# Layer-0 edge messages: the scalar-times-direction products move from the scalar engine to the vector engine

A Trainium2 kernel in raw Bass, reviewed for correctness before it was run.

## The reference

~~~python
import numpy as np
import jax
import jax.numpy as jnp
def _softmax(x, axis=-1):
    return jax.nn.softmax(x, axis=axis)
def _gelu(x):
    return jax.nn.gelu(x, approximate=True)
def _silu(x):
    return jax.nn.silu(x)
def _sigmoid(x):
    return jax.nn.sigmoid(x)
def _layernorm(x, axis=-1, eps=1e-05):
    m = jnp.mean(x, axis=axis, keepdims=True)
    v = jnp.var(x, axis=axis, keepdims=True)
    return (x - m) / jnp.sqrt(v + eps)
def _scatter_add(tgt, idx, src, axis=0):
    return tgt.at[idx].add(src)
def _segment_sum(src, seg, n):
    return jax.ops.segment_sum(src, seg, n)
kernel_name = 'mk_gnn_resnorm_d2_gnn_r8_30dd6c'
def setup_inputs(seed: int=0):
    np.random.seed(seed)
    _w = jnp.asarray
    def _rec_inputs():
        import jax
        import jax.numpy as jnp
        _gk = jax.random.key(seed)
        x = -0.000202 + 1 * jax.random.normal(jax.random.fold_in(_gk, 1), (6250, 128), jnp.float32)
        _s = jax.random.randint(jax.random.fold_in(_gk, 2), (50000,), 0, 6250, jnp.int32)
        _d = jax.random.randint(jax.random.fold_in(_gk, 3), (50000,), 0, 6250, jnp.int32)
        _loop = jnp.arange(6250, dtype=jnp.int32)
        src = jnp.concatenate([_s, _d, _loop])
        dst = jnp.concatenate([_d, _s, _loop])
        _o = jnp.argsort(dst, stable=True)
        src = src[_o]
        dst = dst[_o]
        edge_attr_3 = -0.000451519 + 1.00018 * jax.random.normal(jax.random.fold_in(_gk, 12), (106250, 3), jnp.float32)
        edge_type_4 = jax.random.randint(jax.random.fold_in(_gk, 14), (106250,), 0, 4, jnp.int32)
        edge_weight = jax.random.uniform(jax.random.fold_in(_gk, 15), (106250,), jnp.float32, 0.0, 0.999998)
        return (x, src, dst, edge_attr_3, edge_type_4, edge_weight)
    x, src, dst, edge_attr_3, edge_type_4, edge_weight = _rec_inputs()
    def _L0_gnn_setup():
        import jax, jax.numpy as jnp
        import numpy as np
        N = 6250
        E = 100000
        MUL = 32
        NB = 8
        R_MAX = 1.0
        AVG = 16.0
        SQ3 = 3.0 ** 0.5
        def _radial_embedding(r):
            x = jnp.clip(r / R_MAX, 0.0, 1.0)
            centers = jnp.arange(NB, dtype=jnp.float32) / (NB - 1)
            sigma = 1.0 / (NB - 1)
            emb = jnp.exp(-0.5 * ((x[:, None] - centers[None, :]) / sigma) ** 2)
            emb = emb * NB ** 0.5 * (r <= R_MAX).astype(jnp.float32)[:, None]
            return emb
        key = jax.random.key(seed)
        k = jax.random.split(key, 12)
        inp = {'node_feats': jax.random.normal(k[0], (N, 4 * MUL), dtype=jnp.float32), 'edge_vec': jax.random.normal(k[1], (E, 3), dtype=jnp.float32), 'edge_length': jax.random.uniform(k[2], (E,), dtype=jnp.float32), 'senders': jax.random.randint(k[3], (E,), 0, N, dtype=jnp.int32), 'receivers': jax.random.randint(k[4], (E,), 0, N, dtype=jnp.int32), 'num_nodes': N, 'W_up0': jax.random.normal(k[5], (MUL, MUL), dtype=jnp.float32), 'W_up1': jax.random.normal(k[6], (MUL, MUL), dtype=jnp.float32), 'mlp_w0': jax.random.normal(k[7], (NB, 64), dtype=jnp.float32) / NB ** 0.5, 'mlp_b0': jnp.zeros((64,), dtype=jnp.float32), 'mlp_w1': jax.random.normal(k[8], (64, 64), dtype=jnp.float32) / 8.0, 'mlp_b1': jnp.zeros((64,), dtype=jnp.float32), 'mlp_w2': jax.random.normal(k[9], (64, 4 * MUL), dtype=jnp.float32) / 8.0, 'mlp_b2': jnp.zeros((4 * MUL,), dtype=jnp.float32), 'W_out0': jax.random.normal(k[10], (2 * MUL, MUL), dtype=jnp.float32), 'W_out1': jax.random.normal(k[11], (2 * MUL, MUL), dtype=jnp.float32)}
        return inp
    _L0_gnn_all = _L0_gnn_setup()
    _L0_gnn_in = {k: v for k, v in _L0_gnn_all.items() if k in ('W_up0', 'W_up1', 'mlp_w0', 'mlp_b0', 'mlp_w1', 'mlp_b1', 'mlp_w2', 'mlp_b2', 'W_out0', 'W_out1')}
    del _L0_gnn_all
    def _L1_gnn_setup():
        import jax, jax.numpy as jnp
        import numpy as np
        N, E, H, T = (6250, 75000, 128, 4)
        LN_EPS = 1e-05
        key = jax.random.key(seed)
        ks = jax.random.split(key, 16)
        x = jax.random.normal(ks[0], (N, H), jnp.float32)
        edge_index = jax.random.randint(ks[1], (2, E), 0, N, dtype=jnp.int64)
        edge_type = jax.random.randint(ks[2], (E,), 0, T, dtype=jnp.int64)
        s1 = 1.0 / np.sqrt(2 * H).astype(np.float32)
        s2 = 1.0 / np.sqrt(H).astype(np.float32)
        W1 = jax.random.uniform(ks[3], (T, 2 * H, H), jnp.float32, -s1, s1)
        b1 = jax.random.uniform(ks[4], (T, H), jnp.float32, -s1, s1)
        W2 = jax.random.uniform(ks[5], (T, H, H), jnp.float32, -s2, s2)
        b2 = jax.random.uniform(ks[6], (T, H), jnp.float32, -s2, s2)
        attn_w = jax.random.uniform(ks[7], (T, 2 * H), jnp.float32, -s1, s1)
        attn_b = jax.random.uniform(ks[8], (T,), jnp.float32, -s1, s1)
        w_ih = jax.random.uniform(ks[9], (3 * H, H), jnp.float32, -s2, s2)
        w_hh = jax.random.uniform(ks[10], (3 * H, H), jnp.float32, -s2, s2)
        b_ih = jax.random.uniform(ks[11], (3 * H,), jnp.float32, -s2, s2)
        b_hh = jax.random.uniform(ks[12], (3 * H,), jnp.float32, -s2, s2)
        ln_gamma = jnp.ones((H,), jnp.float32)
        ln_beta = jnp.zeros((H,), jnp.float32)
        return dict(x=x, edge_index=edge_index, edge_type=edge_type, W1=W1, b1=b1, W2=W2, b2=b2, attn_w=attn_w, attn_b=attn_b, w_ih=w_ih, w_hh=w_hh, b_ih=b_ih, b_hh=b_hh, ln_gamma=ln_gamma, ln_beta=ln_beta)
    _L1_gnn_all = _L1_gnn_setup()
    _L1_gnn_in = {k: v for k, v in _L1_gnn_all.items() if k in ('W1', 'b1', 'W2', 'b2', 'attn_w', 'attn_b', 'w_ih', 'w_hh', 'b_ih', 'b_hh', 'ln_gamma', 'ln_beta')}
    del _L1_gnn_all
    return {'x': x, 'src': src, 'dst': dst, 'edge_attr_3': edge_attr_3, 'edge_type_4': edge_type_4, 'edge_weight': edge_weight, 'L0_gnn_W_up0': _L0_gnn_in['W_up0'], 'L0_gnn_W_up1': _L0_gnn_in['W_up1'], 'L0_gnn_mlp_w0': _L0_gnn_in['mlp_w0'], 'L0_gnn_mlp_b0': _L0_gnn_in['mlp_b0'], 'L0_gnn_mlp_w1': _L0_gnn_in['mlp_w1'], 'L0_gnn_mlp_b1': _L0_gnn_in['mlp_b1'], 'L0_gnn_mlp_w2': _L0_gnn_in['mlp_w2'], 'L0_gnn_mlp_b2': _L0_gnn_in['mlp_b2'], 'L0_gnn_W_out0': _L0_gnn_in['W_out0'], 'L0_gnn_W_out1': _L0_gnn_in['W_out1'], 'L1_gnn_W1': _L1_gnn_in['W1'], 'L1_gnn_b1': _L1_gnn_in['b1'], 'L1_gnn_W2': _L1_gnn_in['W2'], 'L1_gnn_b2': _L1_gnn_in['b2'], 'L1_gnn_attn_w': _L1_gnn_in['attn_w'], 'L1_gnn_attn_b': _L1_gnn_in['attn_b'], 'L1_gnn_w_ih': _L1_gnn_in['w_ih'], 'L1_gnn_w_hh': _L1_gnn_in['w_hh'], 'L1_gnn_b_ih': _L1_gnn_in['b_ih'], 'L1_gnn_b_hh': _L1_gnn_in['b_hh'], 'L1_gnn_ln_gamma': _L1_gnn_in['ln_gamma'], 'L1_gnn_ln_beta': _L1_gnn_in['ln_beta']}
def reference(x, src, dst, edge_attr_3, edge_type_4, edge_weight, L0_gnn_W_up0, L0_gnn_W_up1, L0_gnn_mlp_w0, L0_gnn_mlp_b0, L0_gnn_mlp_w1, L0_gnn_mlp_b1, L0_gnn_mlp_w2, L0_gnn_mlp_b2, L0_gnn_W_out0, L0_gnn_W_out1, L1_gnn_W1, L1_gnn_b1, L1_gnn_W2, L1_gnn_b2, L1_gnn_attn_w, L1_gnn_attn_b, L1_gnn_w_ih, L1_gnn_w_hh, L1_gnn_b_ih, L1_gnn_b_hh, L1_gnn_ln_gamma, L1_gnn_ln_beta):
    import jax
    import jax.numpy as jnp
    def _L0_gnn_ref(node_feats, edge_vec, edge_length, senders, receivers, num_nodes, W_up0, W_up1, mlp_w0, mlp_b0, mlp_w1, mlp_b1, mlp_w2, mlp_b2, W_out0, W_out1):
        import jax, jax.numpy as jnp
        import numpy as np
        N = 6250
        E = 100000
        MUL = 32
        NB = 8
        R_MAX = 1.0
        AVG = 16.0
        SQ3 = 3.0 ** 0.5
        def _radial_embedding(r):
            x = jnp.clip(r / R_MAX, 0.0, 1.0)
            centers = jnp.arange(NB, dtype=jnp.float32) / (NB - 1)
            sigma = 1.0 / (NB - 1)
            emb = jnp.exp(-0.5 * ((x[:, None] - centers[None, :]) / sigma) ** 2)
            emb = emb * NB ** 0.5 * (r <= R_MAX).astype(jnp.float32)[:, None]
            return emb
        f32 = jnp.float32
        rhat = edge_vec / (jnp.linalg.norm(edge_vec, axis=-1, keepdims=True) + 1e-12)
        Y1 = SQ3 * rhat
        emb = _radial_embedding(edge_length)
        h = jax.nn.silu(emb @ mlp_w0 + mlp_b0)
        h = jax.nn.silu(h @ mlp_w1 + mlp_b1)
        w = (h @ mlp_w2 + mlp_b2).reshape(-1, 4, MUL)
        s = node_feats[:, :MUL]
        v = node_feats[:, MUL:].reshape(-1, MUL, 3)
        xs = s @ W_up0 / f32(MUL) ** 0.5
        xv = jnp.einsum('nmc,mk->nkc', v, W_up1) / f32(MUL) ** 0.5
        ss = xs[senders]
        vv = xv[senders]
        m0 = w[:, 0] * ss
        m1 = w[:, 1][:, :, None] * ss[:, :, None] * Y1[:, None, :]
        m2 = w[:, 2][:, :, None] * vv
        m3 = w[:, 3] * (jnp.einsum('emc,ec->em', vv, Y1) / SQ3)
        mid_s = jnp.concatenate([m0, m3], axis=1)
        mid_v = jnp.concatenate([m1, m2], axis=1)
        msg_s = jax.ops.segment_sum(mid_s, receivers, num_segments=num_nodes)
        msg_v = jax.ops.segment_sum(mid_v, receivers, num_segments=num_nodes)
        out_s = msg_s @ W_out0 / f32(2 * MUL) ** 0.5
        out_v = jnp.einsum('nmc,mk->nkc', msg_v, W_out1) / f32(2 * MUL) ** 0.5
        out = jnp.concatenate([out_s, out_v.reshape(-1, 3 * MUL)], axis=1)
        return out / max(AVG, 1e-08)
    def _L1_gnn_ref(x, edge_index, edge_type, W1, b1, W2, b2, attn_w, attn_b, w_ih, w_hh, b_ih, b_hh, ln_gamma, ln_beta):
        import jax, jax.numpy as jnp
        import numpy as np
        N, E, H, T = (6250, 75000, 128, 4)
        LN_EPS = 1e-05
        src, dst = (edge_index[0], edge_index[1])
        msg_in = jnp.concatenate([x[src], x[dst]], axis=1)
        n_types = W1.shape[0]
        msgs = jnp.zeros((msg_in.shape[0], W1.shape[2]), x.dtype)
        for t in range(n_types):
            h = jax.nn.relu(msg_in @ W1[t] + b1[t])
            m = h @ W2[t] + b2[t]
            score = jax.nn.sigmoid(msg_in @ attn_w[t] + attn_b[t])
            m = m * score[:, None]
            msgs = msgs + jnp.where((edge_type == t)[:, None], m, 0.0)
        agg = jnp.zeros_like(x).at[dst].add(msgs)
        Hd = x.shape[1]
        gi = agg @ w_ih.T + b_ih
        gh = x @ w_hh.T + b_hh
        r = jax.nn.sigmoid(gi[:, :Hd] + gh[:, :Hd])
        z = jax.nn.sigmoid(gi[:, Hd:2 * Hd] + gh[:, Hd:2 * Hd])
        n = jnp.tanh(gi[:, 2 * Hd:] + r * gh[:, 2 * Hd:])
        x_new = (1.0 - z) * n + z * x
        x_new = x_new + x
        mu = jnp.mean(x_new, axis=-1, keepdims=True)
        var = jnp.mean(jnp.square(x_new - mu), axis=-1, keepdims=True)
        return (x_new - mu) * jax.lax.rsqrt(var + LN_EPS) * ln_gamma + ln_beta
    edge_index = jnp.stack([src, dst])
    x = _layernorm(x + _L0_gnn_ref(x, edge_attr_3, edge_weight, src, dst, 6250, L0_gnn_W_up0, L0_gnn_W_up1, L0_gnn_mlp_w0, L0_gnn_mlp_b0, L0_gnn_mlp_w1, L0_gnn_mlp_b1, L0_gnn_mlp_w2, L0_gnn_mlp_b2, L0_gnn_W_out0, L0_gnn_W_out1), axis=-1)
    x = _layernorm(x + _L1_gnn_ref(x, edge_index, edge_type_4, L1_gnn_W1, L1_gnn_b1, L1_gnn_W2, L1_gnn_b2, L1_gnn_attn_w, L1_gnn_attn_b, L1_gnn_w_ih, L1_gnn_w_hh, L1_gnn_b_ih, L1_gnn_b_hh, L1_gnn_ln_gamma, L1_gnn_ln_beta), axis=-1)
    return x
_drawn_inputs = setup_inputs
def setup_inputs(seed=0):
    import zlib
    import numpy as np
    out = dict(_drawn_inputs(seed))
    spreads = {'L0_gnn_mlp_b0': (0.0, 0.8),
     'L0_gnn_mlp_b1': (0.0, 0.57),
     'L0_gnn_mlp_b2': (0.0, 0.345),
     'L1_gnn_ln_gamma': (1.0, 0.2),
     'L1_gnn_ln_beta': (0.0, 0.1)}
    factors = {'L1_gnn_b1': 8.0,
     'L1_gnn_b2': 3.192,
     'L1_gnn_attn_w': 3.281,
     'L1_gnn_attn_b': 58.784,
     'L1_gnn_b_ih': 7.121,
     'L1_gnn_b_hh': 8.0}
    for name, (base, spread) in spreads.items():
        noise = np.random.default_rng([zlib.crc32(name.encode()), seed]).standard_normal(out[name].shape)
        drawn = base * np.exp(spread * noise) if base else spread * noise
        out[name] = jnp.asarray(drawn.astype(out[name].dtype))
    for name, factor in factors.items():
        out[name] = (out[name] * factor).astype(out[name].dtype)
    return out
~~~

## The kernel before

This version passed the check below.

Parts that the change does not touch are left out, as marked.

~~~python
import concourse.bass as bass
from concourse import mybir
from concourse.alu_op_type import AluOpType as ALU
from contextlib import ExitStack
P = 128
N = 6250
E = 106250
H = 128
MUL = 32
NB = 8
T = 4
WIN = 32
TPS = 8
PPS = TPS // 2
SLOTS = 4
LEADS = (17, 2), (5, 2)
STEPS = -(-E // (P * TPS))
TILES = STEPS * TPS
LTILES = TILES + 2 * TPS
NT = -(-N // P)
NP = NT * P
NACC = NP + 16
NACC0 = NP + P
GRP = 7
NG = NT // GRP
PW = H + 1
HID = 64
ECH = 16
SPC = STEPS // (ECH // 2)
HALF = P * TPS // 2
LN_EPS = 1e-5
OUT_OF_RANGE = 1024.0
UN = 2 * P
UNITS = 23
LAST = UN * UNITS
BOUND = (NT - 1) * P
CH = 3
CHUNKS = -(-NT // CH)
AHEAD = CHUNKS - 3 * SLOTS
END = NT - UN * UNITS // P
LAG = 3
LOOPS = STEPS // SLOTS
RAW_AT = 8, 14
RAWS = len(RAW_AT)
N_LATER = 29
FULL = -(-E // P) - (STEPS - 1) * TPS
FIRST_PART = 4
KEY_AT = 2 * TPS * P + PPS
ROWS = -(-(STEPS + 2) // 16) * 16
f32, bf16 = mybir.dt.float32, mybir.dt.bfloat16
i32, u32 = mybir.dt.int32, mybir.dt.uint32
ACT = mybir.ActivationFunctionType
AX = mybir.AxisListType
# ... lines 54 to 67 left out
class Mem:
    def __init__(self, nc, ctx):
        self.nc, self.ctx = nc, ctx
    def sb(self, name, shape, dt=f32):
        return self.ctx.enter_context(self.nc.sbuf_tensor(name, shape, dt))
    def ps(self, name, shape, dt=f32):
        return self.ctx.enter_context(self.nc.psum_tensor(name, shape, dt))
    def sem(self, name):
        return self.ctx.enter_context(self.nc.semaphore(name))
    def sems(self, name, n):
        return [self.sem(f"{name}{k}") for k in range(n)]
def build(nc, a, out):
    top = ExitStack()
    with top:
# ... lines 82 to 96 left out
        dram = dict(
            emb=nc.dram_tensor("emb_d", [2 * NB, (STEPS + 1) * HALF], f32).ap(),
            length=nc.dram_tensor("length_d", [3 * ECH, SPC * HALF], bf16).ap(),
            node0=nc.dram_tensor("node0_d", [NP, H], f32).ap(),
            p_idx=nc.dram_tensor("p_idx_d", [P, LTILES], u32).ap(),
            q_idx=nc.dram_tensor("q_idx_d", [P, LTILES], u32).ap(),
            key_row=nc.dram_tensor("key_row_d", [ROWS, TPS * P], bf16).ap(),
            x1=nc.dram_tensor("x1_d", [NP, H], f32).ap(),
            x1_t=nc.dram_tensor("x1_t_d", [P, CHUNKS * CH * P], f32).ap(),
            p_tab=nc.dram_tensor("p_tab_d", [NP * T, PW], f32).ap(),
            stage=nc.dram_tensor("stage_d", [P, RAWS, TPS * H], f32).ap(),
            q_tab=nc.dram_tensor("q_tab_d", [CHUNKS * CH * P * T, PW], f32).ap(),
# ... lines 109 to 210 left out
SPANS = [slice(lo * HALF, hi * HALF) for lo, hi in ((0, SPC // 2), (SPC // 2, SPC))]
# ... lines 212 to 220 left out
def prepare(nc, a, k, dram, w, mlp):
    with ExitStack() as ctx:
# ... lines 223 to 242 left out
        WIDE, QUARTER = P // ECH, TILES // 4
# ... lines 244 to 253 left out
        CENTRE, LENGTHS, MLP, NORM, INDICES, KEYS = 1, (2, 3, 4), 5, 6, 7, 8
# ... lines 255 to 259 left out
        XT, BANKS, OWN_TABS, WARM = GRP * P, 3, 5, 2
# ... lines 261 to 275 left out
        RAW_TURNED, RAW_ROWS = [NG + 1 + 2 * r for r in range(RAWS)], [NG + 2 + 2 * r for r in range(RAWS)]
        raw_in = m.sems("raw_in", RAWS)
        G_LANES, G_PART, G_IDENT, G_HIT = 2, 5, 7, 8
        SPLIT = 4 * P
# ... lines 280 to 298 left out
        with nc.Block(no_gpsimd_drain=True) as block:
# ... lines 300 to 538 left out
            def _(e):
# ... lines 540 to 582 left out
                widen(early + 1)
                def first(j):
                    e.matmul(mlp["ps_h"][:], w["w0"][:], emb[0:2 * NB, j * HALF:(j + 1) * HALF], start=True, stop=True)\
                        .then_inc(mlp["h1_mm"], 1)
                e.wait_ge(made, MLP)
                e.wait_ge(tab_ok, NG)
                e.wait_ge(exp_ok, 1)
                first(0)
                widen(early + 2)
                widen(early + 3)
# ... lines 593 to 595 left out
                layer0_third(e, w, mlp, 0, 1)
                first(1)
                widen(early + 5)
                layer0_second(e, w, mlp, 2)
                widen(early + 6)
                e.wait_ge(mlp["h2_ok"], 2)
                first(2)
def start_registers(e, tag):
    return [e.alloc_register(f"{tag}_start{p}") for p in range(PPS)]
# ... lines 605 to 607 left out
def gather_step(e, idx, table, buf, landed, h, tiles=range(TPS)):
    for t in tiles:
# ... lines 610 to 612 left out
        ).then_inc(landed[h], 16)
def gather_loop(e, idx, idx_in, table, buf, landed, used, gate, last_landed, paced, rate, ahead, start, lead, staged=()):
    slots = len(landed)
    def ready(i, h, lead):
        e.wait_ge(idx_in[h], i * 16 + 16)
        e.sem_inc(gate, 1)
        e.wait_ge(used, i * slots + (h + 1))
        e.sem_inc(gate, 1)
        if lead:
# ... lines 622 to 638 left out
    steps(at, start)
    steps(start, LOOPS - 1, lead)
    for h in range(slots):
        ready(LOOPS - 1, h, lead)
        if h < slots - 1:
            gather_step(e, idx, table, buf, landed, h)
# ... lines 645 to 655 left out
class Messages:
# ... lines 657 to 671 left out
    def w3_product(self, e, wt):
        return e.tensor_tensor(self.cols[1][:, :, 3, :], wt[:, :, 3, :], self.vy[:, :, 0, :], ALU.mult)
    def all_components(self, e, y):
        return e.tensor_tensor(self.cols[1][:, :, 0:3, :], spread(self.ws[:], 2, 3), spread(y, 3, MUL), ALU.mult)
    def by_component(self, e, tile, y):
        for c in range(3):
            last = e.activation(self.cols[1][:, tile, c, :], self.ws[:, tile, :], ACT.Copy, scale=y[:, c:c + 1])
# ... lines 679 to 681 left out
class Part(Messages):
    def __init__(self, whole, tiles):
        self.ws, self.vy = whole.ws[:, tiles], whole.vy[:, tiles]
        self.cols = [c[:, tiles] for c in whole.cols]
def edges0(nc, a, k, dram, w, later, v, mlp, left):
    with ExitStack() as ctx:
        m = Mem(nc, ctx)
        idx, gx, idx_in, landed = (w[n] for n in ("idx", "gx", "idx_in", "landed"))
        emb = m.sb("emb0", [2 * NB, 2, HALF])
        msgs = [Messages(m, str(h)) for h in range(2)]
        hot = m.sb("hot0", [P, 2, TPS, P])
        stats, mv, rstd = m.sb("stats0", [P, END, 6]), m.sb("mv0", [P, END, 2]), m.sb("rstd0", [P, END])
        row_of = m.sb("row_of", [3, 3])
        ps_h, ps_x, ps_w = (mlp[n] for n in ("ps_h", "ps_x", "ps_w"))
        ps_a = m.ps("ps_a", [P, 2, 4, P])
        emb_in, last_landed = m.sems("emb_in", 2), m.sem("last_landed")
        hit, n_hit, count_ok, count_in = m.sb("hits", [P, LTILES]), m.sb("n_hit", [P, 2]), m.sem("count_ok"), m.sem("count_in")
        h1_mm, h2_mm, h2_ok, w_mm = (mlp[n] for n in ("h1_mm", "h2_mm", "h2_ok", "w_mm"))
        gate = gate_x = k["gate"]
        used, half_ok, plain_ok, ws_ok, y_ok, own, sum_mm, acc_own = (
            m.sem(n) for n in ("used", "half_ok", "plain_ok", "ws_ok", "y_ok", "own0", "sum_mm", "acc_own"))
        later_ld, iota_ok, w_ok, w_own, sums_ok = (m.sem(n) for n in ("later_ld", "iota_ok", "w_ok", "w_own0",
                                                                                "sums_ok0"))
        o_mm, x_ld, x_used, own_x, var_ok, root_ok, x1_ok, t_mm, t_ok, p_mm, p_even, p_odd = (
            m.sem(n + "_0") for n in ("o_mm", "x_ld", "x_used", "own_x", "var_ok", "root_ok", "x1_ok",
                                      "t_mm", "t_ok", "p_mm", "p_even", "p_odd"))
        x1_st, xt_st, p_st, pad_st = (m.sem(n + "_0") for n in ("x1_st", "xt_st", "p_st", "pad_st"))
        IOTA, OWN_X, HW = 3, 3, 2 * PW
        y_ps = [ps_a[:, h, 2, 0:3 * TPS].rearrange("p (t c) -> p t c", c=3) for h in range(2)]
        n_ps = ps_a[0:1, 1, 2, P - 2:P]
        src_v = a["src"].bitcast(u32)
        x_g = a["x"].rearrange("(t p) f -> p t f", p=P)
        x1_g = dram["x1"].rearrange("(t p) f -> p t f", p=P)
        p_g = dram["p_tab"].rearrange("(t p y) f -> p t (y f)", p=P, y=T)
        acc = k["acc"][:, 0:2 * NACC0].rearrange("p (b n) -> p b n", b=2)
        UB = UN // P
        flat = "p t f -> p (t f)"
        w_bank = [[ps_w[:, h, 4 * b:4 * b + 4, :].rearrange(flat) for b in range(2)] for h in range(2)]
        unit_bank = [ps_x[:], w_bank[0][0], w_bank[0][1], ps_h[:]]
        ends = [w_bank[0][0], w_bank[0][1], ps_h[:], w_bank[1][0], w_bank[1][1], ps_a[:, 1].rearrange(flat)]
        TWO, ONE = slice(0, END - 1), slice(END - 1, END)
        parts = slice(0, FIRST_PART), slice(FIRST_PART, FULL)
        with nc.Block(no_gpsimd_drain=True) as block:
            @block.sync
            def _(e):
# ... lines 727 to 745 left out
                def store_x1_t(g):
                    e.wait_ge(t_ok, g + 1)
                    e.sem_inc(gate_x, 1)
                    e.dma_start(dram["x1_t"][:, bass.ds(g * UN, UN)], v["x1_t"]).then_inc(xt_st, 16)
                def steps(i, unit, before, last=False, idx_from=0):
                    for u in range(SLOTS):
                        if not last and u >= idx_from:
                            e.wait_ge(landed[u], i * (16 * TPS) + 16 * TPS)
                            load_idx(i * SLOTS + (u + SLOTS), u)
                        if not last:
                            load_emb(i * SLOTS + u, 1 - u % 2)
                        if before and u == 1:
                            store_tables(i - (LAG + 1))
                        if unit and u == 2:
                            if not last:
                                load_x(i - (LAG - 1))
                            store_x1(i - LAG)
# ... lines 763 to 787 left out
                steps(LAG, True, False)
                with e.Fori(LAG + 1, LOOPS - 1) as i:
                    steps(i, True, True)
                e.dma_start(v["x_in_e"], x_g[:, NT - END:NT, :]).then_inc(pad_st, 16)
                steps(LOOPS - 1, True, True, last=True)
                store_tables(UNITS - 1)
                def store_rows(part, tiles):
# ... lines 795 to 809 left out
                for h in range(2):
                    e.wait_ge(emb_in[h], 16 * (STEPS // 2 - 1))
                for s in (x1_st, xt_st, p_st):
                    e.wait_ge(s, 16 * (UNITS + 1))
                e.wait_ge(pad_st, 16 * (2 + END))
                left.run(e, "sync", flag)
            @block.gpsimd
            def _(e):
                e.wait_ge(idx_in[SLOTS - 1], 16)
                e.sem_inc(gate, 1)
                e.wait_ge(mlp["stage_st"][1], 16)
                e.sem_inc(gate, 1)
                gather_step(e, idx, dram["node0"], gx, landed, SLOTS - 1)
                gather_loop(e, idx, idx_in, dram["node0"], gx, landed, used, gate, last_landed, h2_mm, 1, 1, *LEADS[0],
                            staged=[(RAW_AT[r], dram["stage"][:, r, :], mlp["stage_st"][r], n) for r, n in ((0, 2), (1, 1))])
                left.run(e, "gpsimd", left.flag(e, "gpsimd"))
            @block.scalar
            def _(e):
                def components(j, h, tiles):
                    for t in tiles:
                        last = msgs[h].by_component(e, t, w["y"][:, bass.ds(j * TPS + t, 1), :]
                                                    .rearrange("p t c -> p (t c)"))
                    return last
                CLEAR = (T * NACC - v["end"]) // (LAG * SLOTS)
                assert CLEAR * LAG * SLOTS == T * NACC - v["end"]
                def clear_high(j):
                    e.wait_ge(mlp["emb_st"], 16 * ECH)
                    e.activation(k["acc"][:, bass.ds(j * CLEAR + v["end"], CLEAR)],
                                 k["zero"][:, 0:1].to_broadcast([P, CLEAR]), ACT.Copy)
                def copy_sums(g, added):
                    e.wait_ge(acc_own, added + 2)
                    e.wait_ge(o_mm, g + 1)
                    e.sem_inc(gate_x, 1)
                    e.activation(v["sums"], acc[:, :, bass.ds(g * UN, UN)], ACT.Copy).then_inc(sums_ok, 1)
                def clear_sums(g):
                    e.wait_ge(sums_ok, g + 1)
                    e.sem_inc(gate_x, 1)
                    e.activation(acc[:, :, bass.ds(g * UN, UN)], k["zero"][:].rearrange("p (b n) -> p b n", b=2),
                                 ACT.Copy)
                def root(value, tiles):
                    e.wait_ge(var_ok, value)
                    e.activation(rstd[:, tiles], rstd[:, tiles], ACT.Sqrt).then_inc(root_ok, 1)
                def nodes_t(g):
                    e.wait_ge(t_mm, g + 1)
                    e.wait_ge(xt_st, g * 16 + 16)
                    e.activation(v["x1_t"], ps_x[:, 0:UN], ACT.Copy).then_inc(t_ok, 1)
                def table_out(g, t, bank=ps_x[:]):
                    e.wait_ge(p_mm, g * 4 + (2 * t + 2))
                    if t == 0:
                        e.wait_ge(p_st, g * 16 + 16)
                    e.activation(v["p_buf"][:, t, HW:2 * HW], bank[:, 0:HW], ACT.Copy).then_inc(p_odd, 1)
                def steps(i, unit, before, last=False):
                    for u in range(SLOTS):
                        j, h = i * SLOTS + u, u % 2
                        if not last or u < SLOTS - 2:
                            e.wait_ge(ws_ok, j + 1)
                            components(j, h, range(0, TPS // 2))
                            layer0_silu(e, w, mlp, 1, j + 3)
                            components(j, h, range(TPS // 2, TPS)).then_inc(y_ok, 1)
                        if before and u == 0:
                            table_out(i - (LAG + 1), 1)
                        if unit and u == 2:
                            nodes_t(i - LAG)
                        if unit and u == 3 and not last:
                            table_out(i - LAG, 0)
                        if not last or u < SLOTS - 2:
                            layer0_silu(e, w, mlp, 2, j + 3)
                        if not unit:
                            clear_high(j)
                        if unit and u == 0:
                            copy_sums(i - LAG, i * SLOTS)
                        if unit and u == 1:
                            clear_sums(i - LAG)
                            e.preload_act_table(ACT.Sqrt)
                            root(i - (LAG - 1), slice(0, UB))
                            if not last:
                                e.preload_act_table(ACT.Silu)
                e.preload_act_table(ACT.Silu)
                e.wait_ge(mlp["row_st"], 16)
                low = KEY_AT + TPS * P // 2
                e.activation(k["acc"][:, 0:low], k["zero"][:, 0:1].to_broadcast([P, low]), ACT.Copy).then_inc(acc_own, 1)
                with e.Fori(0, LAG) as i:
                    steps(i, False, False)
                steps(LAG, True, False)
                with e.Fori(LAG + 1, LOOPS - 1) as i:
                    steps(i, True, True)
                steps(LOOPS - 1, True, True, last=True)
                def end_copy(part, tiles):
                    n = (tiles.stop - tiles.start) * P
# ... lines 899 to 915 left out
            def _(e):
                def first(h, emb_value):
                    e.wait_ge(emb_in[h], emb_value)
                    e.matmul(ps_h[:], w["w0"][:], emb[:, h, :], start=True, stop=True).then_inc(h1_mm, 1)
                def sums(h, b, tiles=slice(0, TPS)):
                    for t in range(tiles.start, tiles.stop):
                        last = e.matmul(ps_a[:, h, b, :], msgs[h].tile(t, b), hot[:, h, t, :], start=t == tiles.start,
# ... lines 923 to 952 left out
                def end_sums(added, part, tiles):
                    e.wait_ge(acc_own, added)
                    for t in range(tiles.start, tiles.stop):
                        last = node_sums(acc[:, :, LAST + t * P:LAST + (t + 1) * P], ps_a[:, 0, t - tiles.start, :])
# ... lines 957 to 965 left out
                def last_sums(part):
                    e.wait_ge(half_ok, STEPS + part)
                    e.wait_ge(acc_own, STEPS if part == 0 else STEPS + 2)
                    sums(1, 0, parts[part])
                def last_components(part):
                    e.wait_ge(plain_ok, STEPS + 1 + part)
                    sums(1, 1, parts[part]).then_inc(sum_mm, 1)
                def steps(i, unit, before, last=False):
                    for u in range(SLOTS - 1 if last else SLOTS):
                        j, h = i * SLOTS + u, u % 2
                        early_weights = last and u == SLOTS - 2
                        if early_weights:
                            e.wait_ge(plain_ok, j + 1)
                            layer0_third(e, w, mlp, 1 - h, j + 2)
                        e.wait_ge(half_ok, j + 1)
                        e.wait_ge(acc_own, j + 1)
                        sums(h, 0)
                        if not early_weights:
                            e.wait_ge(plain_ok, j + 1)
                            layer0_third(e, w, mlp, 1 - h, j + 2)
                        if before and u == 0:
                            table(i - (LAG + 1), 1, 1)
                        if unit and u == 2:
                            nodes_t(i - LAG)
                        if unit and u == 3:
                            table(i - LAG, 0, 1)
                        if not last or u < SLOTS - 2:
                            layer0_second(e, w, mlp, j + 3)
                        e.wait_ge(plain_ok, j + 2)
                        if not last or u < SLOTS - 2:
                            e.wait_ge(y_ok, j + 1)
                        sums(h, 1).then_inc(sum_mm, 1)
                        if unit and u == 0:
                            nodes_out(i - LAG)
                        if unit and u == 2:
                            table(i - LAG, 0, 0)
                        if unit and u == 3:
                            table(i - LAG, 1, 0)
                        if not last or u < SLOTS - 3:
                            e.wait_ge(h2_ok, j + 3)
                            first(1 - h, i * (16 * SLOTS // 2) + 16 * (u // 2 + 1))
                e.sem_inc(acc_own, 1)
                e.sem_inc(plain_ok, 1)
                e.sem_inc(p_odd, 1)
                e.sem_inc(o_mm, 1)
                with e.Fori(0, LAG) as i:
                    steps(i, False, False)
                e.wait_ge(count_in, 1)
                e.wait_ge(acc_own, LAG * SLOTS + 1)
                e.matmul(n_ps, k["one"][:], n_hit[:], start=True, stop=True).then_inc(count_ok, 1)
                e.wait_ge(w_ok, 1)
                steps(LAG, True, False)
                with e.Fori(LAG + 1, LOOPS - 1) as i:
                    steps(i, True, True)
                steps(LOOPS - 1, True, True, last=True)
                flag = left.flag(e, "tensor")
                end_sums(STEPS + 1, 0, TWO)
# ... lines 1023 to 1048 left out
            def _(e):
# ... lines 1050 to 1053 left out
                def add(j, h, part=0):
                    e.load([reg], k["start"][0:1, bass.ds(j * PPS, 1)])
                    at = acc[:, :, bass.ds(e.snap(reg, min_val=0, max_val=N), P)]
                    e.wait_ge(sum_mm, j + (1 + part))
                    e.wait_ge(acc_own, j + (2 + part))
                    e.tensor_tensor(at, at, ps_a[:, h, 0:2, :], ALU.add).then_inc(acc_own, 1)
                def residual(x1, out, x_in, x_value, done, tiles):
                    e.wait_ge(o_mm, done + 2)
# ... lines 1062 to 1116 left out
                def bias_parts(own_w):
                    whole = v["bias_f"].rearrange("p t n -> p (t n)")
                    split3(e, own_w, whole, *(v["parts"][:, r, :] for r in range(3)), whole)
                def bias_rows(own_w):
                    own_w.then(e.tensor_scalar(v["bias"], v["parts"][:, 0, :], row_of[:, 0:1], None, ALU.mult))
# ... lines 1122 to 1127 left out
                def last_part(part):
                    j, h, u, tiles = STEPS - 1, 1, SLOTS - 1, parts[part]
                    wt, x, mine = tiles_of(ps_w[:, h])[:, tiles], tiles_of(gx[:, u])[:, tiles], Part(msgs[h], tiles)
                    return (wt, x[:, :, 0, :], x[:, :, 1:4, :],
                            w["y"][:, j * TPS + tiles.start:j * TPS + tiles.stop, :], mine)
                def last_first(part):
                    wt, s, vec, y, mine = last_part(part)
                    if part == 0:
                        e.wait_ge(landed[SLOTS - 1], (LOOPS - 1) * (16 * TPS) + 16 * FIRST_PART)
                    else:
                        e.wait_ge(last_landed, 16 * (FULL - FIRST_PART))
                    mine.vy_product(e, vec, y).then_inc(own, 1)
                    e.wait_ge(w_mm, STEPS)
                    mine.ws_product(e, wt, s).then_inc(ws_ok, 1)
                    mine.w0_product(e, wt, s)
                    mine.w2_product(e, wt, vec).then_inc(half_ok, 1)
                def last_second(part):
                    wt, s, vec, y, mine = last_part(part)
                    e.wait_ge(ws_ok, STEPS + part)
                    mine.all_components(e, y)
                    for c in (1, 2):
                        e.wait_ge(own, (STEPS - 1 + part) * 3 + c)
                        mine.dot_sum(e, c).then_inc(own, 1)
                    e.wait_ge(own, (STEPS - 1 + part) * 3 + 3)
                    mine.w3_product(e, wt).then_inc(plain_ok, 1)
                def messages(i, u, first=False, unit=False, before=False, whole=False, counted=False):
                    j, h = i * SLOTS + u, u % 2
                    wt, x, mine = tiles_of(ps_w[:, h]), tiles_of(gx[:, u]), msgs[h]
                    s, vec, y = x[:, :, 0, :], x[:, :, 1:4, :], w["y"][:, bass.ds(j * TPS, TPS), :]
                    e.wait_ge(landed[u], i * (16 * TPS) + 16 * TPS)
                    mine.vy_product(e, vec, y_ps[h]).then_inc(own, 1)
                    e.wait_ge(w_mm, j + 1)
                    mine.ws_product(e, wt, s).then_inc(ws_ok, 1)
                    mine.w0_product(e, wt, s)
                    mine.w2_product(e, wt, vec).then_inc(half_ok, 1)
                    if whole:
                        e.wait_ge(ws_ok, j + 1)
                        mine.all_components(e, y)
                    e.wait_ge(own, j * 3 + 1)
                    mine.dot_sum(e, 1).then_inc(own, 1)
                    e.wait_ge(half_ok, j + 1)
                    e.sem_inc(used, 1)
                    if counted:
                        left_over()
                    if not first:
                        add(j - 1, 1 - h)
                    e.tensor_copy(y_ps[1 - h], w["y"][:, bass.ds(j * TPS + TPS, TPS), :])
                    e.wait_ge(own, j * 3 + 2)
                    mine.dot_sum(e, 2).then_inc(own, 1)
                    e.wait_ge(own, j * 3 + 3)
                    mine.w3_product(e, wt).then_inc(plain_ok, 1)
                    if before and u == 0:
                        table_out(i - (LAG + 1), 1)
                    if unit and u == 1:
                        unit_residual(i - LAG)
                    if unit and u == 2:
# ... lines 1184 to 1186 left out
                    one_hot(j + 1, 1 - h)
                e.sem_inc(used, SLOTS)
                e.tensor_copy(y_ps[0], w["y"][:, 0:TPS, :])
                e.tensor_copy(ps_a[:, :, IOTA, :], spread(k["iota"][:, 0:P], 1, 2)).then_inc(iota_ok, 1)
                e.wait_ge(iota_ok, 1)
                one_hot(0, 0)
                messages(0, 0, first=True)
                own_w = Own(e, w_own)
                messages(0, 1)
                messages(0, 2)
                in_block(own_w, w["dloc"], P)
                messages(0, 3)
                count(own_w, 0)
                messages(1, 0)
                in_block(own_w, k["dloc"], WIN)
                messages(1, 1)
                count(own_w, 1)
                e.sem_inc(count_in, 1)
                messages(1, 2)
                keys(own_w)
                messages(1, 3)
                output_weights(own_w)
                messages(2, 0)
                table_weights(own_w)
                messages(2, 1)
                bias_parts(own_w)
                messages(2, 2)
                bias_rows(own_w)
                e.sem_inc(w_ok, 1)
                messages(2, 3)
                messages(LAG, 0, unit=True, counted=True)
                for u in range(1, SLOTS):
                    messages(LAG, u, unit=True)
                with e.Fori(LAG + 1, LOOPS - 1) as i:
                    for u in range(SLOTS):
                        messages(i, u, unit=True, before=True)
                for u in range(SLOTS - 1):
                    messages(LOOPS - 1, u, unit=True, before=True, whole=u == SLOTS - 2)
                last_first(0)
                last_second(0)
                add(STEPS - 2, 0)
                table_out(UNITS - 1, 0)
                last_first(1)
                residual(v["x1_e"][:, TWO, :], ps_a[:, 0, 0:END - 1, :], v["x_in_e"][:, TWO, :], (pad_st, 32), UNITS, TWO)
                add(STEPS - 1, 1)
                last_second(1)
                normalise(v["x1_e"], UNITS, TWO)
                table_out(UNITS - 1, 1, unit_bank[2])
                add(STEPS - 1, 1, 1)
                residual(v["x1_e"][:, ONE, :], ps_a[:, 0, 0:1, :], v["x_in_e"][:, ONE, :], (pad_st, 32), UNITS + 1, ONE)
                normalise(v["x1_e"], UNITS + 1, ONE)
                flag = left.flag(e, "vector")
                for t in range(END):
                    e.wait_ge(p_mm, 4 * UNITS + 2 * t + 1)
                    e.tensor_tensor(v["p_buf_e"][:, t, 0:HW], ends[2 * t][:, 0:HW], v["bias_r"], ALU.add)\
                        .then_inc(p_even, 1)
# ... lines 1243 to 1285 left out
def leftover0(nc, a, k, dram, w, v):
    with ExitStack() as ctx:
        m = Mem(nc, ctx)
        idx, emb = m.sb("idx_l", [P, TPS], u32), m.sb("emb_l", [2 * NB, HALF])
        gx, msgs = m.sb("gx_l", [P, TPS, H]), Messages(m, "_l")
        h1, h2 = m.sb("h1_l", [P, HALF]), m.sb("h2_l", [P, HALF])
        hot, at_node = m.sb("hot_l", [P, TPS, P]), m.sb("at_node", [P, TPS])
# ... lines 1293 to 1308 left out
        def gather(e, index):
            gather_all(e, idx, dram["node0"], gx, gather_l)
            return arrived(e, gather_l, index[0] * (16 * TPS) + 16 * TPS, nop)
        def messages(e, index):
            e.tensor_copy(at_node[:], dst[:])
            msgs.ws_product(e, wt, x[:, :, 0, :])
            msgs.w0_product(e, wt, x[:, :, 0, :])
            msgs.w2_product(e, wt, x[:, :, 1:4, :])
            return msgs.vy_product(e, x[:, :, 1:4, :], w["y"][:, bass.ds(index[0] * TPS, TPS), :])
        def by_component(e, index):
            for t in range(TPS):
                last = msgs.by_component(e, t, w["y"][:, bass.ds(index[0] * TPS + t, 1), :]
                                         .rearrange("p t c -> p (t c)"))
            return last
# ... lines 1323 to 1325 left out
        def sums(e, index):
            for b in range(2):
                for t in range(TPS):
                    last = e.matmul(ps_a[:, b, :], msgs.tile(t, b), hot[:, t, :], start=t == 0, stop=t == TPS - 1)
# ... lines 1330 to 1516 left out
def edges1(nc, k, dram, later, nodes, out, left):
    with ExitStack() as ctx:
        m = Mem(nc, ctx)
        groups = (slice(0, 3), slice(3, 6), slice(6, TPS))
        NQ = len(groups)
# ... lines 1522 to 1572 left out
        REST = ((UNITS, UN), (UNITS + 1, NP - (UNITS + 1) * UN))
        OWN_F, OWN_N = 3, 6
# ... lines 1575 to 1589 left out
        with nc.Block(no_gpsimd_drain=True) as block:
# ... lines 1591 to 1599 left out
            def _(e):
# ... lines 1601 to 1654 left out
                def store(g, n, z):
                    e.wait_ge(y_ok, g + 1)
                    e.dma_start(out_g[:, bass.ds(g * (UN // P), n // P), :], z["mid"][:, 0:n // P, :]).then_inc(y_st, 16)
                for s in (xt_used, xr_used):
# ... lines 1659 to 1670 left out
                for (g, n), z, u in zip(REST, (first_rest, last_rest), (1, 0)):
                    e.wait_ge(used, SLOTS + STEPS - SLOTS + u + 1)
                    e.wait_ge(xt_ld, 16 * g)
                    load_x_t(g, n, z)
# ... lines 1675 to 1700 left out
            def _(e):
# ... lines 1702 to 1739 left out
                def chunk_stored(c):
                    if c < AHEAD:
                        e.wait_ge(q_first[c % CH], 16 * (c // CH + 1))
                    else:
                        for s in range(CH):
                            e.wait_ge(q_st[s], 16 * (c - AHEAD + 2))
                def steps(i, unit, before, first=False, last=False, table=False):
                    for u in range(SLOTS):
                        j, h = i * SLOTS + u, u % 2
# ... lines 1749 to 1808 left out
            def _(e):
# ... lines 1810 to 1816 left out
                def node_sums(g, n, steps_done, z=usual):
                    nodes = bass.ds(g * UN, n)
                    e.wait_ge(acc_own, steps_done * PPS + 1)
                    e.wait_ge(score_own, steps_done * PPS + 1)
                    if z is not last_rest:
# ... lines 1822 to 1862 left out
                def q_table(i, u, s):
                    if s == 0:
                        e.wait_ge(xq_ld[u % 2], i * (16 * SLOTS // 2) + 16 * (u // 2 + 1))
                    for b in range(2):
                        e.wait_ge(q_ev, i * (2 * CH * SLOTS) + (2 * (CH * u + s) + b + 1))
                        e.matmul(ps_u[:, b, 0:2 * PW], xq[u % 2][:, s * P:(s + 1) * P],
                                 w_q[:, b * (2 * PW):(b + 1) * (2 * PW)], start=True, stop=True).then_inc(q_mm, 1)
                def steps(i, unit, before, table=False, final=False):
                    for u in range(SLOTS):
                        h, j = u % 2, i * SLOTS + u
# ... lines 1873 to 1900 left out
                        for n in range(2):
                            last = e.matmul(ps_s[:, h], sc[:, n].rearrange("p g w -> p (g w)"), hot_n[:, h, n::2, :],
                                            start=n == 0, stop=n == 1)
                        last.then_inc(sum_mm, 1)
                        if table:
                            for s in range(2, CH):
# ... lines 1907 to 1938 left out
            def _(e):
# ... lines 1940 to 1951 left out
                def adds(j, h):
                    starts = run_starts(e, k, j, regs)
                    e.wait_ge(sum_mm, j + 1)
                    for p in range(PPS):
                        at = acc[:, :, bass.ds(starts[p], WIN)]
                        mine = slice(WIN * p, WIN * p + T)
                        at_s = k["acc_s"][mine, bass.ds(starts[p], WIN)]
                        e.wait_ge(acc_own, j * PPS + (p + 1))
                        e.tensor_tensor(at, at, ps_g[:, h, p, :].rearrange("p (t n) -> p t n", t=T), ALU.add)\
                            .then_inc(acc_own, 1)
                        e.wait_ge(score_own, j * PPS + (p + 1))
                        e.tensor_tensor(at_s, at_s, ps_s[mine, h, p, :], ALU.add).then_inc(score_own, 1)
                def clear_first(lo, hi):
# ... lines 1965 to 1967 left out
                    e.memset(first_buf[:, some, :], 0.0).then_inc(zero_ok, 1)
                def edge_rows(i, u, before, clear=False, final=False):
                    j, h = i * SLOTS + u, u % 2
                    gone = final and u == SLOTS - 1
# ... lines 1972 to 1980 left out
                    if not final or u < SLOTS - 2:
                        if before:
                            e.wait_ge(sum_mm, j)
                        rows_hot(h, i * (16 * SLOTS // 2) + 16 * (u // 2 + 2))
                    e.wait_ge(pre_ok, j * NQ + NQ)
# ... lines 1986 to 2037 left out
                def rest_result(g, n, by_pool, z):
                    c = z["at"]
                    inverse_root(g, 1, by_pool, z)
                    for b in range(n // P):
                        last = e.tensor_scalar(z["mid"][:, b, :], z["mid"][:, b, :], mv[:, c + b, 0:1],
                                               rstd[:, c + b:c + b + 1], ALU.subtract, ALU.mult)
                    last.then_inc(y_ok, 1)
                def moments(g, n, at, z, rows):
                    done, c = own_count(g, z) * OWN_N + at, z["at"]
# ... lines 2047 to 2104 left out
                def result(g, n, z=usual):
                    normalise(g, n, 1, z).then_inc(y_ok, 1)
                def steps(i, first, unit, before, last=False):
                    for u in range(SLOTS):
                        if last and u == SLOTS - 1:
# ... lines 2110 to 2167 left out
def kernel(**inputs):
# ... lines 2169 to 2173 left out
    aps = {n: nc.dram_tensor(f"in_{n}", v.shape, mybir.dt.from_np(v.dtype), kind="ExternalInput").ap()
           for n, v in arrays.items()}
    out = nc.dram_tensor("out", (NP, H), f32, kind="ExternalOutput").ap()
# ... lines 2177 to 2179 left out
def lay_out(np, inputs):
# ... lines 2181 to 2190 left out
    arrays = {
# ... lines 2192 to 2201 left out
        "mlp_b0": np.tile(inputs[L0 + "mlp_b0"], 2).reshape(P, 1),
        "mlp_b1": np.tile(inputs[L0 + "mlp_b1"], 2).reshape(P, 1),
        "mlp_b2": np.tile(inputs[L0 + "mlp_b2"], 4).reshape(1, 4 * P),
# ... lines 2205 to 2229 left out
~~~

## The change

The three component products of each edge message were 24 small activations per step on the scalar engine. The change replaces them with one `all_components` call on the vector engine, which already computes every other product of the message. The call takes the directions from the PSUM copy `y_ps[h]` that `vy_product` uses, so only one of its inputs comes from SBUF. The scalar engine is left with the SiLUs and the node work. The semaphore `y_ok` goes away, because `plain_ok` now covers the whole second half of the message.

~~~diff
--- before.py
+++ after.py
@@ -697,10 +697,10 @@
         emb_in, last_landed = m.sems("emb_in", 2), m.sem("last_landed")
         hit, n_hit, count_ok, count_in = m.sb("hits", [P, LTILES]), m.sb("n_hit", [P, 2]), m.sem("count_ok"), m.sem("count_in")
         h1_mm, h2_mm, h2_ok, w_mm = (mlp[n] for n in ("h1_mm", "h2_mm", "h2_ok", "w_mm"))
         gate = gate_x = k["gate"]
-        used, half_ok, plain_ok, ws_ok, y_ok, own, sum_mm, acc_own = (
-            m.sem(n) for n in ("used", "half_ok", "plain_ok", "ws_ok", "y_ok", "own0", "sum_mm", "acc_own"))
+        used, half_ok, plain_ok, ws_ok, own, sum_mm, acc_own = (
+            m.sem(n) for n in ("used", "half_ok", "plain_ok", "ws_ok", "own0", "sum_mm", "acc_own"))
         later_ld, iota_ok, w_ok, w_own, sums_ok = (m.sem(n) for n in ("later_ld", "iota_ok", "w_ok", "w_own0",
                                                                                 "sums_ok0"))
         o_mm, x_ld, x_used, own_x, var_ok, root_ok, x1_ok, t_mm, t_ok, p_mm, p_even, p_odd = (
             m.sem(n + "_0") for n in ("o_mm", "x_ld", "x_used", "own_x", "var_ok", "root_ok", "x1_ok",
@@ -824,13 +824,8 @@
                             staged=[(RAW_AT[r], dram["stage"][:, r, :], mlp["stage_st"][r], n) for r, n in ((0, 2), (1, 1))])
                 left.run(e, "gpsimd", left.flag(e, "gpsimd"))
             @block.scalar
             def _(e):
-                def components(j, h, tiles):
-                    for t in tiles:
-                        last = msgs[h].by_component(e, t, w["y"][:, bass.ds(j * TPS + t, 1), :]
-                                                    .rearrange("p t c -> p (t c)"))
-                    return last
                 CLEAR = (T * NACC - v["end"]) // (LAG * SLOTS)
                 assert CLEAR * LAG * SLOTS == T * NACC - v["end"]
                 def clear_high(j):
                     e.wait_ge(mlp["emb_st"], 16 * ECH)
@@ -859,14 +854,11 @@
                         e.wait_ge(p_st, g * 16 + 16)
                     e.activation(v["p_buf"][:, t, HW:2 * HW], bank[:, 0:HW], ACT.Copy).then_inc(p_odd, 1)
                 def steps(i, unit, before, last=False):
                     for u in range(SLOTS):
-                        j, h = i * SLOTS + u, u % 2
+                        j = i * SLOTS + u
                         if not last or u < SLOTS - 2:
-                            e.wait_ge(ws_ok, j + 1)
-                            components(j, h, range(0, TPS // 2))
                             layer0_silu(e, w, mlp, 1, j + 3)
-                            components(j, h, range(TPS // 2, TPS)).then_inc(y_ok, 1)
                         if before and u == 0:
                             table_out(i - (LAG + 1), 1)
                         if unit and u == 2:
                             nodes_t(i - LAG)
@@ -991,10 +983,8 @@
                             table(i - LAG, 0, 1)
                         if not last or u < SLOTS - 2:
                             layer0_second(e, w, mlp, j + 3)
                         e.wait_ge(plain_ok, j + 2)
-                        if not last or u < SLOTS - 2:
-                            e.wait_ge(y_ok, j + 1)
                         sums(h, 1).then_inc(sum_mm, 1)
                         if unit and u == 0:
                             nodes_out(i - LAG)
                         if unit and u == 2:
@@ -1149,9 +1139,9 @@
                         e.wait_ge(own, (STEPS - 1 + part) * 3 + c)
                         mine.dot_sum(e, c).then_inc(own, 1)
                     e.wait_ge(own, (STEPS - 1 + part) * 3 + 3)
                     mine.w3_product(e, wt).then_inc(plain_ok, 1)
-                def messages(i, u, first=False, unit=False, before=False, whole=False, counted=False):
+                def messages(i, u, first=False, unit=False, before=False, counted=False):
                     j, h = i * SLOTS + u, u % 2
                     wt, x, mine = tiles_of(ps_w[:, h]), tiles_of(gx[:, u]), msgs[h]
                     s, vec, y = x[:, :, 0, :], x[:, :, 1:4, :], w["y"][:, bass.ds(j * TPS, TPS), :]
                     e.wait_ge(landed[u], i * (16 * TPS) + 16 * TPS)
@@ -1159,11 +1149,10 @@
                     e.wait_ge(w_mm, j + 1)
                     mine.ws_product(e, wt, s).then_inc(ws_ok, 1)
                     mine.w0_product(e, wt, s)
                     mine.w2_product(e, wt, vec).then_inc(half_ok, 1)
-                    if whole:
-                        e.wait_ge(ws_ok, j + 1)
-                        mine.all_components(e, y)
+                    e.wait_ge(ws_ok, j + 1)
+                    mine.all_components(e, y_ps[h])
                     e.wait_ge(own, j * 3 + 1)
                     mine.dot_sum(e, 1).then_inc(own, 1)
                     e.wait_ge(half_ok, j + 1)
                     e.sem_inc(used, 1)
@@ -1220,9 +1209,9 @@
                 with e.Fori(LAG + 1, LOOPS - 1) as i:
                     for u in range(SLOTS):
                         messages(i, u, unit=True, before=True)
                 for u in range(SLOTS - 1):
-                    messages(LOOPS - 1, u, unit=True, before=True, whole=u == SLOTS - 2)
+                    messages(LOOPS - 1, u, unit=True, before=True)
                 last_first(0)
                 last_second(0)
                 add(STEPS - 2, 0)
                 table_out(UNITS - 1, 0)
~~~

## The check

The check is the build for the chip, then a run in the instruction-level simulator with its race detector on. The run must end, and the outputs must be finite and agree with the reference within bounds. The ways it can end:

A. it passes
B. a data race: two accesses to the same memory (SBUF, PSUM or DRAM) that nothing orders, a PSUM bank conflict among them
C. a semaphore race: a wait that different increments can meet, or an increment or clear that is not ordered with a wait and can change what the wait sees
D. deadlock or hang: instructions wait on each other for ever, whether the build finds the cycle, the simulator stops, or the run times out
E. NaN or inf turns up in an output or on the way
F. wrong values: finite, but they differ from the reference by more than the check allows
G. a read of memory that was never written or still holds another tile's data, or an access out of bounds
H. the build refuses the kernel: no space, an operand or instruction that the hardware rules do not allow, or a check of the builder such as low-precision accumulation
I. the chip stops the program with an error

## The review, before the run

**Semaphore counts.** `y_ok` loses its creation, its increment and its only visible wait together. `ws_ok` still rises once per `messages` call, so `e.wait_ge(ws_ok, j + 1)` is met by the `ws_product` of the same step. The last step still waits for `STEPS + part`. No wait becomes unreachable, so no new deadlock appears.

**`cols[1]`, read by the PE.** The vector engine now writes components 0:3 before `w3_product(...).then_inc(plain_ok, 1)`. The PE starts `plain_ok` at 1 and waits for `plain_ok >= j + 2` before `sums(h, 1)`. That wait means `w3_product(j)` has finished, and `all_components(j)` precedes it in the same queue. Dropping `y_ok` is sound here.

**`cols[1]` and `ws`, used again.** The buffers `msgs[h]` return after two steps. `add(j-2)`, issued in `messages(j-1)`, waited for `sum_mm >= j-1`, so the PE has read the old columns. `ws` now belongs to the vector engine alone.

**Scalar engine running earlier.** The shown `clear_high`, `copy_sums`, `clear_sums`, `root`, `nodes_t` and `table_out` keep their own waits. The PE order first, second, third protects the MLP buffers through `h1_mm` and `h2_mm`. The deleted `ws_ok` wait does not appear to order anything else.

**Shapes and dtypes.** `spread(ws, 2, 3)` and `spread(y_ps[h], 3, MUL)` both give `[P, 8, 3, 32]`, matching `cols[1][:, :, 0:3, :]`. One input is in PSUM and one in SBUF, which is allowed. The data in `y_ps[h]` belongs to step j and is overwritten only in `messages(j+1)`, so the values are right.

**PSUM bank of `y_ps[h]`: the place that deserves the least trust.** `ps_a` is `[P, 2, 4, P]` in fp32, so `ps_a[:, h]` is 4·128·4 = 2048 bytes, exactly one bank. `sums(h, 0)` writes bytes 0–511 of that bank. `y_ps[h]` is `ps_a[:, h, 2, 0:24]`, bytes 1024–1119 of the same bank and the same partitions.

Before the change, the only read of `y_ps[h]` in a step was `vy_product`. It stands ahead of `w2_product(...).then_inc(half_ok, 1)`. After that increment the vector engine touched only bank `1-h` of `ps_a`: `add(j - 1, 1 - h)`, the copy into `y_ps[1 - h]`, the one-hot for `1 - h`, and in one call `left_over()`. The old `whole` path also ran after `half_ok`, but it read `y` from SBUF.

The new call `mine.all_components(e, y_ps[h])` comes after the `half_ok` increment. The PE waits for `half_ok >= j + 1` and `acc_own >= j + 1`, then issues `sums(h, 0)` into bank h.

The second wait does not hold it back. `acc_own` starts with 2 increments, and `add(j-2)` in `messages(j-1)` brings it to j+1. For j = 0 the PE's own increment already meets it. `hot` for step j was built one step earlier.

So when `w2_product` finishes, the PE is free to run eight matmuls into bank h. At that moment the vector engine starts a 768-element read of bank h, at least 0.8 µs at one element per cycle. Its wait on `ws_ok` is already satisfied. Nothing orders the two, in nearly every step.

The Trainium skill's PSUM page says that two engines on one bank and quadrant collide even at disjoint columns, and that the hardware raises an error instead of arbitrating. A detector that knows banks should report this at one of the first steps. If it compared bytes only, the kernel would probably pass, since the values are correct.

Two repairs are plain: read `y` from SBUF as the old `whole` path did, or signal `half_ok` only after `all_components`.

Chances: A 12%, B 80%, C 2%, D 1%, E 1%, F 1%, G 1%, H 1%, I 1%.

Forecast: B

## The result

The version failed with a data race.

~~~text
PsumBankConflict: PSUM bank conflict (core 0): PE WRITE(ps_a) and the earlier DVE READ(ps_a) both use PSUM bank 6, partitions 0-31, and nothing orders them: the earlier instruction is DVE instruction #66 and engine PE is only synchronized with DVE instructions through #65. Two engines may not access one 2048-byte PSUM bank within the same 32-partition quadrant at the same time, reads included and whether or not their bytes overlap (here partitions 0-127 on DVE and 0-127 on PE): the bank is one single-ported RAM per partition and the hardware does not arbitrate. On trn2 the NEFF runs to completion and NRT reports TRAINIUM_NC_ERROR_TYPE_PSUM_COLLISION (NRT_EXEC_COMPLETED_WITH_ERR, code 1004), a colliding read can return corrupted data and a colliding Activation or DVE write is mostly dropped; measured for every pairing of a PE write, an Activation read or write and a DVE read or write in one block, clean across quadrants and across banks. Order the two with a semaphore wait, or put them on different banks. (neuron-cc's scheduler fences such pairs, in a pass concourse does not run; Tile serializes the accesses to each PSUM bank.)
Prior Instruction I-3274 : DVE TensorTensor wait:S[ws_ok]>=1 out=[dt.float32@msg0_set+1024:[[2048, 128], [128, 8], [1, 96]]] in=[dt.float32@ws0_set:[[256, 128], [32, 8], [0, 3], [1, 32]], dt.float32@ps_a_set+256:[[1024, 128], [1, 24], [0, 32]]] op=AluOpType.mult 
Current Instruction I-2526 :  PE Matmult wait:S[acc_own]>=R[PE_tmp_2522] out=[dt.float32@ps_a_set:[[1024, 128], [1, 128]]] in=[dt.float32@hot0_set:[[2048, 128], [1, 128]], dt.float32@msg0_set:[[2048, 128], [1, 128]]] start_tensor_calc=True stop_tensor_calc=False tile_size=(128, 128) tile_position=(0, 0) 
~~~

## The repair

A later version passed the same check. Against the failing version:

~~~diff
--- before.py
+++ after.py
@@ -1143,21 +1143,21 @@
                 def messages(i, u, first=False, unit=False, before=False, counted=False):
                     j, h = i * SLOTS + u, u % 2
                     wt, x, mine = tiles_of(ps_w[:, h]), tiles_of(gx[:, u]), msgs[h]
                     s, vec, y = x[:, :, 0, :], x[:, :, 1:4, :], w["y"][:, bass.ds(j * TPS, TPS), :]
                     e.wait_ge(landed[u], i * (16 * TPS) + 16 * TPS)
                     mine.vy_product(e, vec, y_ps[h]).then_inc(own, 1)
                     e.wait_ge(w_mm, j + 1)
                     mine.ws_product(e, wt, s).then_inc(ws_ok, 1)
                     mine.w0_product(e, wt, s)
-                    mine.w2_product(e, wt, vec).then_inc(half_ok, 1)
                     e.wait_ge(ws_ok, j + 1)
                     mine.all_components(e, y_ps[h])
+                    mine.w2_product(e, wt, vec).then_inc(half_ok, 1)
                     e.wait_ge(own, j * 3 + 1)
                     mine.dot_sum(e, 1).then_inc(own, 1)
                     e.wait_ge(half_ok, j + 1)
                     e.sem_inc(used, 1)
                     if counted:
                         left_over()
                     if not first:
                         add(j - 1, 1 - h)
                     e.tensor_copy(y_ps[1 - h], w["y"][:, bass.ds(j * TPS + TPS, TPS), :])
~~~

## Why

The fault is a bank conflict between the vector engine and the PE, caused by where the new read stands in `messages`.

In the failing version the vector engine's order is:

- `mine.w2_product(e, wt, vec).then_inc(half_ok, 1)`
- `e.wait_ge(ws_ok, j + 1)`
- `mine.all_components(e, y_ps[h])`

`y_ps[h]` is a view into `ps_a[:, h, 2, ...]`. `ps_a` is `[P, 2, 4, P]` in fp32, so each `ps_a[:, h]` is 4·128·4 = 2048 bytes, one whole bank. The PE's `sums(h, 0)` writes `ps_a[:, h, 0, :]`, which lies in that same bank.

The PE enters that bank after `e.wait_ge(half_ok, j + 1)` and `e.wait_ge(acc_own, j + 1)`. The first wait proves only that `w2_product` and what stands before it in the vector queue have finished. The read that follows it in the vector queue is not covered. The second wait adds nothing: at j = 0 it asks for 1, and the PE's own `e.sem_inc(acc_own, 1)` supplies that.

The message matches this step by step.

- The prior instruction carries `wait:S[ws_ok]>=1`. `ws_ok >= j + 1` gives j = 0, so it is `all_components` in `messages(0, 0, first=True)`.
- Its second input is `ps_a_set+256`. That is element 2·128, the start of `y_ps[0]`.
- The current instruction is a matmul writing `ps_a_set` from element 0, with `hot0_set` and `msg0_set` at offset 0 and `start_tensor_calc=True`. That is the first matmul of `sums(0, 0)`.
- "the earlier instruction is DVE instruction #66 and engine PE is only synchronized with DVE instructions through #65". Number 65 is then the `w2_product` whose `half_ok` the PE waited for, and 66 is the read just behind it.

Before the change the fast path made no such late read. The components were computed on the scalar engine from `w["y"]` in SBUF. The `whole` path also ran `all_components` after `half_ok`, but with `y` from SBUF. In both versions `vy_product` reads `y_ps[h]` ahead of `half_ok`.

The repair moves one line: `mine.w2_product(e, wt, vec).then_inc(half_ok, 1)` now comes after `mine.all_components(e, y_ps[h])`. The vector queue runs in order, so `half_ok >= j + 1` now covers every read of `y_ps[h]` in step j. On the other side, `add(j-2)` in `messages(j-1)` waits for the `sum_mm` of step j-2 before that call's `tensor_copy` refills bank h. The vector engine's use of `y_ps[h]` therefore lies between two PE bursts. This cures the conflict and does not merely silence the check, because the order it adds is a real one. The cost is that the PE is released for its first sums one product later; no run here timed it.

The removal of `y_ok`, of `components` and of the `whole` argument has nothing to do with the failure. The repaired version keeps all three removals and passes.

Only the first conflict was reported. That the same order is missing in the later calls of `messages` follows from the code and was not shown by a run.

## On a chip

Yes, it would do harm when the two accesses overlap in time: the Trainium skill's page on PSUM states that a PE write and a VectorE read on one bank and quadrant raise a collision error even at disjoint columns, and that the colliding read mostly returns wrong data. The tool message agrees, says that the colliding read can return corrupted data, and names code 1004. This program was not run on a chip, but the code starts the read just as the PE is released, so an overlap is likely.

## The review in hindsight

The review was right in both letter and place. The deciding step was to compute that `ps_a[:, h]` fills one 2048-byte bank, and then to ask which vector instruction the PE's `half_ok` wait really covers. It also showed with numbers that `acc_own` does not hold the PE back, and its second repair is the one that was made.

One sentence claimed more than the printed lines support: "After that increment the vector engine touched only bank `1-h` of `ps_a`". Lines 1184 to 1186, the body of `one_hot` and the body of `unit_residual` are left out, so that could only be inferred from the earlier version's pass. The forecast did not depend on it. Its phrase "in nearly every step" is a sound reading of the code, though the run shows only j = 0.

## What to carry to other kernels

When an operand is switched from SBUF to a PSUM view, or an instruction that reads PSUM is added, work out the bank of the view and list every other engine that uses that bank, whatever the columns. Then check that the semaphore releasing the other engine is raised where it covers the last access to the bank, for example by that access or by an engine instruction behind it in the same queue, as in the repair, or behind a wait for that access or an explicit drain, and not by an instruction ahead of it. On the vector engine, whose queue is in order, a completion increment covers its own instruction and those before it; an instruction placed after it is not covered by that increment even if it is next in line.
